# DLRM forward pass: two feature-interaction layers and a top MLP

A Trainium2 kernel in raw Bass, and a series of changes to it. Each change is traced through the code, then its result is given.

Pool gathers embedding rows from 32 tables. The kernel then walks 64 steps of 512 columns: ACT and DVE stage and split the features, PE transposes them into `pt`, ACT copies them to `xf` and `xs`, and SP bounces them through `x_dram` into the two halves of `xd`. In each step DVE multiplies pairs into five `zf` slots, ACT and DVE or Pool split at least half of them into high and low parts, and PE accumulates the layers in `py1` and `py2`. ACT applies the ReLUs, and the sums go into `acc1` and `acc2`, by DVE for steps below `GA` and by Pool after. `steps` unrolls steps 0 to 9, 62 and 63 and puts 10 to 61 in one `Fori` of two steps a turn; the engines are ordered by explicit semaphore counts, most of which `Step` computes.

## The inputs

The reference program's inputs, by name, type and shape:

~~~text
dense_ctx: float32 [512, 16]
ids: int32 [512, 32]
tbl_0: float32 [125000, 64]
tbl_1: float32 [125000, 64]
tbl_2: float32 [125000, 64]
tbl_3: float32 [1000, 64]
tbl_4: float32 [12500, 64]
tbl_5: float32 [12500, 64]
tbl_6: float32 [1250, 64]
tbl_7: float32 [12500, 64]
tbl_8: float32 [1250, 64]
tbl_9: float32 [1000, 64]
tbl_10: float32 [1000, 64]
tbl_11: float32 [1000, 64]
tbl_12: float32 [12500, 64]
tbl_13: float32 [1250, 64]
tbl_14: float32 [1250, 64]
tbl_15: float32 [1250, 64]
tbl_16: float32 [1000, 64]
tbl_17: float32 [12500, 64]
tbl_18: float32 [12500, 64]
tbl_19: float32 [12500, 64]
tbl_20: float32 [1250, 64]
tbl_21: float32 [1250, 64]
tbl_22: float32 [1250, 64]
tbl_23: float32 [1250, 64]
tbl_24: float32 [1000, 64]
tbl_25: float32 [1250, 64]
tbl_26: float32 [1250, 64]
tbl_27: float32 [1000, 64]
tbl_28: float32 [1000, 64]
tbl_29: float32 [1250, 64]
tbl_30: float32 [1250, 64]
tbl_31: float32 [1250, 64]
W_top1: float32 [208, 512]
b_top1: float32 [512]
W_top2: float32 [512, 256]
b_top2: float32 [256]
W_top3: float32 [256, 1]
L0_rec_w0: float32 [128, 1024]
L0_rec_b0: float32 [128]
L0_rec_w1: float32 [128, 2048]
L0_rec_b1: float32 [128]
~~~

## The kernel

This version passes the check below.

~~~python
from contextlib import ExitStack
import concourse.bass as bass
from concourse import mybir
import numpy as np
F32 = mybir.dt.float32
F32R = mybir.dt.float32r
I32 = mybir.dt.int32
ALU = mybir.AluOpType
ACT = mybir.ActivationFunctionType
AX_X = mybir.AxisListType.X
P = 128
B, F, D = 512, 32, 64
H = 64
NC = B // P
ND = 4
N = ND * P
G = NC * D // ND
GC = D // ND
T1, T2 = 4, 16
XROWS = 48
BAND = 2 * F + 3
SLOTS = 5
GA = 6
LOADS = 6
P_NAMES = ["P0", "P1"]
Q_NAMES = ["Q%d" % j for j in range(T2 // 2)]
FILLED = Q_NAMES[2:]
LAST = G - 1
MODES = {
    "A": dict(P0="V", P1="F", S="V", Q0="F", Q1="V", Q2="F", Q3="V", Q4="F", Q5="V", Q6="F", Q7="V"),
    "B": dict(P0="V", P1="P", S="V", Q0="P", Q1="V", Q2="P", Q3="P", Q4="V", Q5="P", Q6="F", Q7="P"),
}
V_LAG = 2
LEAD = 3
def mode(g, name):
    return MODES["A" if g < GA else "B"][name]
def pairs(g):
    return (P_NAMES if g < LAST else []) + (Q_NAMES if g >= 0 else [])
def events(kind, g):
    if kind in ("mult", "used"):
        return pairs(g)
    if kind == "hi":
        return [n for n in pairs(g) if mode(g, n) != "F"]
    if kind in ("lo_v", "lo_p"):
        return [n for n in pairs(g) if mode(g, n) == kind[-1].upper()]
    if kind in ("slo_v", "slo_p"):
        return ["S"] if g < LAST and mode(g, "S") == kind[-1].upper() else []
    if kind == "fill":
        return FILLED if g >= 0 else []
    raise ValueError(kind)
def back(g, name, by):
    at, rel = pairs(g).index(name) - by, 0
    while at < 0:
        rel -= 1
        if g + rel < -1:
            return None
        at += len(pairs(g + rel))
    return rel, pairs(g + rel)[at]
def slot(g, name):
    return (sum(len(pairs(i)) for i in range(-1, g)) + pairs(g).index(name)) % SLOTS
class Step:
    def __init__(self, g, reg=None, reg0=0):
        self.g, self.reg, self.reg0 = g, reg, reg0
    def affine(self, value, per):
        return value if self.reg is None else self.reg * (2 * per) + (value - per * self.reg0)
    def count(self, kind, rel=0, name=None):
        g = self.g + rel
        before = sum(len(events(kind, i)) for i in range(-1, g))
        own = events(kind, g)
        value = before + (len(own) if name is None else own.index(name) + 1)
        return self.affine(value, len(events(kind, self.g)))
    def nth(self, rel=0, per=1, off=0):
        return self.affine(per * (self.g + rel + 1) + off, per)
def need(eng, sem, value):
    if not isinstance(value, int) or value > 0:
        eng.wait_ge(sem, value)
def steps(eng, body):
    start, end = GA + 4, LAST - 1
    for g in range(start):
        body(Step(g))
    with eng.Fori(start // 2, end // 2) as turn:
        for u in range(2):
            body(Step(start + u, turn, start))
    for g in range(end, G):
        body(Step(g))
def view(t, offset, dims):
    whole = t[:]
    return bass.AP(tensor=whole.tensor, offset=offset, ap=[list(whole.ap[0])] + [list(d) for d in dims])
def dlrm_tower(nc, dense_ctx, ids, tables, W_top1, b_top1, W_top2, b_top2, W_top3, w0, b0, w1, b1,
               eye, band_const, out):
    with ExitStack() as ctx:
        def sb(name, shape, dt=F32):
            return ctx.enter_context(nc.sbuf_tensor(name, shape, dt))
        def sem(name):
            return ctx.enter_context(nc.semaphore(name))
        emb = sb("emb", [P, F, NC, D])
        idx = sb("idx", [P, NC, F], I32)
        wf = sb("wf", [P, T1 + T2, P])
        wh = sb("wh", [P, T1 + T2, P], F32R)
        wl = sb("wl", [P, T1 + T2, P], F32R)
        wSf = sb("wSf", [P, P])
        wS = sb("wS", [P, P], F32R)
        ident = sb("ident", [P, P])
        bandf = sb("bandf", [P, BAND])
        spread = sb("spread", [P, len(FILLED) * 2, P], F32R)
        bias0 = sb("bias0", [P, 1])
        bias1 = sb("bias1", [P, 1])
        xd = sb("xd", [P, 2, LOADS, N])
        xs = sb("xs", [P, 2, N], F32R)
        xf = sb("xf", [F, N])
        stage = sb("stage", [P, ND, 3, F])
        zf = sb("zf", [P, SLOTS, 2, N])
        zh = sb("zh", [P, SLOTS, 2, N], F32R)
        zl = sb("zl", [P, SLOTS, 2, N], F32R)
        zSf = sb("zSf", [P, N])
        zS = sb("zS", [P, 2, N], F32R)
        hid = sb("hid", [P, 2, N])
        dir1 = sb("dir1", [P, N])
        dir2 = sb("dir2", [P, 2, N])
        acc1 = sb("acc1", [P, NC, N])
        acc2 = sb("acc2", [P, NC, N])
        wt1a = sb("wt1a", [P, B])
        wt1b = sb("wt1b", [P, B])
        wt1c = sb("wt1c", [16, B])
        wt2 = sb("wt2", [P, 4, 256])
        wt3 = sb("wt3", [P, 2])
        bt1 = sb("bt1", [P, 4])
        bt2 = sb("bt2", [P, 2])
        dense = sb("dense", [P, NC, 16])
        denseT = sb("denseT", [16, B])
        xd_flat = xd[:].rearrange("p a t n -> p (a t n)")
        w0_twice = xd_flat[:, 0:2048]
        w0_ext = xd_flat[:, 2048:4096]
        w1_nat = xd_flat[:, 4096:6144]
        zf_flat = zf[:].rearrange("p a t n -> p (a t n)")
        w1_ext = zf_flat[:, 0:4096]
        sym = zf_flat[:, 4096:4096 + 512]
        sym16 = zf_flat[:, 4608:4608 + 128]
        acc2_flat = acc2[:].rearrange("p c n -> p (c n)")
        w1_rot = acc2_flat
        zsum1, zsum2 = zf_flat[:, 0:512], zf_flat[:, 512:1024]
        act1 = zf_flat[:, 1024:3072].rearrange("p (m n) -> p m n", m=4)
        act2 = zf_flat[:, 3072:4096].rearrange("p (m n) -> p m n", m=2)
        yrow = zf_flat[0:1, 4096:4608]
        px = ctx.enter_context(nc.psum_tensor("px", [P, 4, N], F32))
        py1 = ctx.enter_context(nc.psum_tensor("py1", [P, N], F32))
        py2 = ctx.enter_context(nc.psum_tensor("py2", [P, N], F32))
        pt = ctx.enter_context(nc.psum_tensor("pt", [P, ND, P], F32))
        pw = ctx.enter_context(nc.psum_tensor("pw", [P, N], F32))
        x_dram = nc.dram_tensor("x_dram", [2, XROWS, N], F32, kind="Internal").ap()
        ids_in = sem("ids_in")
        consts_in = sem("consts_in")
        cin_in = sem("cin_in")
        top_in = sem("top_in")
        gathered = [sem("gathered%d" % c) for c in range(NC)]
        zeroed = sem("zeroed")
        w_doubled = sem("w_doubled")
        w_turned = sem("w_turned")
        w_high = sem("w_high")
        w_low = sem("w_low")
        s_low = sem("s_low")
        stage_hi = sem("stage_hi")
        stage_lo = sem("stage_lo")
        turned = sem("turned")
        xf_ready = sem("xf_ready")
        xs_ready = sem("xs_ready")
        x_stored = sem("x_stored")
        x_loaded = [sem("x_loaded0"), sem("x_loaded1")]
        mult = sem("mult")
        hi = sem("hi")
        lo_v = sem("lo_v")
        lo_p = sem("lo_p")
        used = sem("used")
        fill = sem("fill")
        s_mult = sem("s_mult")
        s_hi = sem("s_hi")
        slo_v = sem("slo_v")
        slo_p = sem("slo_p")
        y1_ready = sem("y1_ready")
        hid_ready = sem("hid_ready")
        dir1_ready = sem("dir1_ready")
        dir2_ready = sem("dir2_ready")
        acc1_v, acc1_p = sem("acc1_v"), sem("acc1_p")
        acc2_v, acc2_p = sem("acc2_v"), sem("acc2_p")
        zsum_ready = sem("zsum_ready")
        dense_turned, dense_ready = sem("dense_turned"), sem("dense_ready")
        top_mm, top_act = sem("top_mm"), sem("top_act")
        y_ready, y_out = sem("y_ready"), sem("y_out")
        lo_sem = {"V": lo_v, "P": lo_p}
        lo_kind = {"V": "lo_v", "P": "lo_p"}
        def need_low(eng, st, rel, name):
            m = mode(st.g + rel, name)
            need(eng, lo_sem[m], st.count(lo_kind[m], rel, name))
        def need_s_low(eng, st, rel):
            if st.g + rel < -1:
                return
            if mode(st.g + rel, "S") == "V":
                need(eng, slo_v, st.count("slo_v", rel))
            else:
                need(eng, slo_p, st.count("slo_p", rel))
        def pair_tiles(name):
            t = 2 * int(name[1])
            return (t, t) if name[0] == "P" else (T1 + t, t)
        def need_acc1(eng, st, rel):
            if st.g + rel < GA:
                need(eng, acc1_v, st.nth(rel))
            else:
                need(eng, acc1_p, st.nth(rel, off=-GA))
        def need_acc2(eng, st, rel):
            if st.g + rel < GA:
                need(eng, acc2_v, st.nth(rel))
            else:
                need(eng, acc2_p, st.nth(rel, off=-GA))
        def chunk_sum(acc, st, rel):
            if st.reg is None:
                return acc[:, (st.g + rel) // GC, :]
            return acc[:, bass.ds(st.nth(rel - 1) // GC, 1), :].rearrange("p a n -> p (a n)")
        def add_dir2(eng, done, st, rel):
            eng.wait_ge(dir2_ready, st.nth(rel))
            s = chunk_sum(acc2, st, rel)
            if st.g + rel > 0:
                need_acc2(eng, st, rel - 1)
            eng.tensor_tensor(s, s, dir2[:, (st.g + rel) % 2, :], ALU.add).then_inc(done, 1)
        def add_dir1(eng, done, st):
            eng.wait_ge(dir1_ready, st.nth(1))
            s = chunk_sum(acc1, st, 0)
            if st.g > 0:
                need_acc1(eng, st, -1)
            eng.tensor_tensor(s, s, dir1[:], ALU.add).then_inc(done, 2)
        block = ctx.enter_context(nc.Block())
        @block.sync
        def _(sp):
            sp.dma_start(idx[:], ids.rearrange("(c p) f -> p c f", p=P)).then_inc(ids_in, 16)
            sp.dma_start(ident[:], eye).then_inc(consts_in, 16)
            sp.dma_start(bandf[:], band_const).then_inc(consts_in, 16)
            sp.dma_start(w0_twice[:, 0:1024], w0).then_inc(cin_in, 16)
            sp.dma_start(w0_twice[:, 1024:2048], w0).then_inc(cin_in, 16)
            sp.dma_start(w1_nat, w1).then_inc(cin_in, 16)
            sp.dma_start(bias0[:], b0.rearrange("(p a) -> p a", a=1)).then_inc(consts_in, 16)
            sp.dma_start(bias1[:], b1.rearrange("(p a) -> p a", a=1)).then_inc(consts_in, 16)
            for half in range(2):
                sp.dma_start(wt1a[H * half:H * half + H, :], W_top1[0:H, :]).then_inc(top_in, 16)
            sp.dma_start(wt1b[:], W_top1[H:H + P, :]).then_inc(top_in, 16)
            sp.dma_start(wt1c[:], W_top1[H + P:H + P + 16, :]).then_inc(top_in, 16)
            sp.dma_start(wt2[:], W_top2.rearrange("(k p) n -> p k n", p=P)).then_inc(top_in, 16)
            sp.dma_start(wt3[:], W_top3.rearrange("(k p) n -> p (k n)", p=P), allow_slow_non_contiguous=True).then_inc(top_in, 16)
            sp.dma_start(bt1[:], b_top1.rearrange("(k p) -> p k", p=P), allow_slow_non_contiguous=True).then_inc(top_in, 16)
            sp.dma_start(bt2[:], b_top2.rearrange("(k p) -> p k", p=P), allow_slow_non_contiguous=True).then_inc(top_in, 16)
            sp.dma_start(dense[:], dense_ctx.rearrange("(c p) n -> p c n", p=P)).then_inc(top_in, 16)
            def load_x(st, rel):
                s = (st.g + rel) % 2
                sp.wait_ge(xf_ready, st.nth(rel))
                sp.dma_start(x_dram[s, 0:F, :], xf[:]).then_inc(x_stored, 16)
                sp.dma_start(x_dram[s, F:XROWS, :], xf[0:XROWS - F, :]).then_inc(x_stored, 16)
                sp.wait_ge(x_stored, st.nth(rel, 32))
                src = x_dram[s]
                def rows(r, dj):
                    return bass.AP(tensor=src.tensor, offset=src.offset + r * N, ap=[[dj * N, 4], [N, F], [1, N]])
                tiles = [(4, rows(0, 0)), (5, rows(16, 0))] + [(t, rows(4 * t, 1)) for t in range(T1)]
                for t, ap in tiles:
                    sp.dma_start(xd[:, s, t, :], ap).then_inc(x_loaded[s], 16)
            sp.wait_ge(w_turned, 6)
            load_x(Step(0), 0)
            load_x(Step(1), 0)
            def step(st):
                if st.g + 2 < G:
                    load_x(st, 2)
            steps(sp, step)
            sp.wait_ge(y_ready, 1)
            sp.dma_start(out.rearrange("b a -> a b"), yrow).then_inc(y_out, 16)
            sp.wait_ge(y_out, 16)
        @block.gpsimd
        def _(pool):
            pool.wait_ge(ids_in, 16)
            for c in range(NC):
                for f in range(F):
                    pool.indirect_dma_start(
                        out=emb[:, f, c, :], out_offset=None, in_=tables[f],
                        in_offset=bass.IndirectOffsetOnAxis(ap=idx[:, c, f:f + 1], axis=0),
                    ).then_inc(gathered[c], 16)
            def low(st, rel, name):
                if mode(st.g + rel, name) != "P":
                    return
                s = slot(st.g + rel, name)
                pool.wait_ge(hi, st.count("hi", rel, name))
                pool.tensor_tensor(zl[:, s], zf[:, s], zh[:, s].bitcast(F32), ALU.subtract).then_inc(lo_p, 1)
            def step(st):
                if st.g < GA:
                    return
                for name in pairs(st.g):
                    low(st, 0, name)
                    if name == "P1" and mode(st.g, "S") == "P":
                        pool.wait_ge(s_hi, st.nth(1))
                        s = (st.g + 1) % 2
                        pool.tensor_tensor(zS[H:P, s], zSf[H:P], zS[H:P, s].bitcast(F32),
                                           ALU.subtract).then_inc(slo_p, 1)
                    if name == "Q2" and st.g > GA:
                        add_dir2(pool, acc2_p, st, -1)
                    if name == "Q6" and st.g % 2 == 0 and st.g < LAST:
                        add_dir1(pool, acc1_p, st)
            pool.wait_ge(acc1_v, GA)
            pool.wait_ge(acc2_v, GA)
            steps(pool, step)
            add_dir2(pool, acc2_p, Step(LAST), 0)
        @block.scalar
        def _(act):
            banks = [px[:, 0], px[:, 1], px[:, 2], px[:, 3], pw[:]]
            for b in range(5):
                act.wait_ge(w_turned, b + 1)
                dst = slice(4 * b, 4 * b + 4)
                act.activation(wh[:, dst].rearrange("p t n -> p (t n)"), banks[b], ACT.Copy).then_inc(w_high, 1)
                act.activation(wf[:, dst].rearrange("p t n -> p (t n)"), banks[b], ACT.Copy).then_inc(w_high, 1)
            act.wait_ge(w_turned, 6)
            act.activation(wS[:], pt[:, 0, :], ACT.Copy).then_inc(w_high, 1)
            act.activation(wSf[:], pt[:, 0, :], ACT.Copy).then_inc(w_high, 1)
            act.wait_ge(consts_in, 64)
            act.wait_ge(zeroed, 1)
            def stage_x(st, rel):
                if st.g + rel >= 1:
                    act.wait_ge(turned, st.nth(rel - 1))
                cols = emb[:].rearrange("p f c d -> p f (c d)")[:, :, bass.ds(st.nth(rel - 1, ND), ND)].rearrange("p f d -> p d f")
                act.activation(stage[:, :, 2, :], cols, ACT.Copy).then_inc(stage_hi, 1)
                act.activation(stage[:, :, 0, :].bitcast(F32R), cols, ACT.Copy).then_inc(stage_hi, 1)
            def copy_xf(st, rel):
                act.wait_ge(turned, st.nth(rel))
                if st.g + rel >= 1:
                    act.wait_ge(x_stored, st.nth(rel - 1, 32))
                act.activation(xf[:], pt[2 * F:3 * F].rearrange("p a n -> p (a n)"), ACT.Copy).then_inc(xf_ready, 1)
            def copy_xs(st, rel):
                if st.g + rel >= 2:
                    act.wait_ge(fill, st.count("fill", rel - 2))
                act.activation(xs[0:2 * F, (st.g + rel) % 2], pt[0:2 * F].rearrange("p a n -> p (a n)"),
                               ACT.Copy).then_inc(xs_ready, 1)
            def high(st, name):
                if mode(st.g, name) == "F":
                    return
                s = slot(st.g, name)
                act.wait_ge(mult, st.count("mult", 0, name))
                prev = back(st.g, name, SLOTS)
                if prev is not None:
                    act.wait_ge(used, st.count("used", *prev))
                act.activation(zh[:, s], zf[:, s], ACT.Copy).then_inc(hi, 1)
            def high_s(st):
                act.wait_ge(s_mult, st.nth(1))
                if st.g >= 1:
                    act.wait_ge(y1_ready, st.nth(-1))
                act.activation(zS[:, (st.g + 1) % 2], zSf[:], ACT.Copy).then_inc(s_hi, 1)
            def finish_1(st):
                s = (st.g + 1) % 2
                act.wait_ge(y1_ready, st.nth(1))
                if st.g >= 1:
                    act.wait_ge(mult, st.count("mult", -1, "Q7"))
                act.activation(hid[0:H, s], py1[0:H], ACT.Relu, bias=bias0[0:H]).then_inc(hid_ready, 1)
                act.activation(hid[H:P, s], py1[0:H], ACT.Relu, bias=bias0[0:H]).then_inc(hid_ready, 1)
                if s == 0 and st.g >= 1:
                    need_acc1(act, st, 0)
                act.activation(dir1[H * s:H * s + H], py1[H:P], ACT.Relu, bias=bias0[H:P]).then_inc(dir1_ready, 1)
            def finish_2(st, rel):
                act.wait_ge(used, st.count("used", rel, "Q7"))
                if st.g + rel >= 2:
                    need_acc2(act, st, rel - 2)
                act.activation(dir2[:, (st.g + rel) % 2], py2[:], ACT.Relu, bias=bias1[:]).then_inc(dir2_ready, 1)
            act.wait_ge(gathered[0], 16 * F)
            act.wait_ge(s_low, 3)
            for k in range(2):
                stage_x(Step(k), 0)
                copy_xf(Step(k), 0)
                copy_xs(Step(k), 0)
            start = Step(-1)
            for name in P_NAMES:
                high(start, name)
            high_s(start)
            finish_1(start)
            def step(st):
                if st.g == GA:
                    for c in range(1, NC):
                        act.wait_ge(gathered[c], 16 * F)
                for name in pairs(st.g):
                    high(st, name)
                    if name == "P1":
                        high_s(st)
                        if st.g + 2 < G:
                            stage_x(st, 2)
                    if name == "Q1" and st.g >= 1:
                        finish_2(st, -1)
                    if name == "Q4" and st.g < LAST:
                        finish_1(st)
                    if name == "Q6" and st.g + 2 < G:
                        copy_xf(st, 2)
                    if name == "Q7" and st.g + 2 < G:
                        copy_xs(st, 2)
            steps(act, step)
            finish_2(Step(LAST), 0)
            for m in range(4):
                act.wait_ge(top_mm, m + 1)
                act.activation(act1[:, m], px[:, m], ACT.Relu, bias=bt1[:, m:m + 1]).then_inc(top_act, 1)
            for m in range(2):
                act.wait_ge(top_mm, 4 + m + 1)
                act.activation(act2[:, m], (py1, py2)[m][:], ACT.Relu, bias=bt2[:, m:m + 1]).then_inc(top_act, 1)
            act.wait_ge(top_mm, 7)
            act.activation(yrow, pw[0:1, :], ACT.Copy).then_inc(y_ready, 1)
        @block.vector
        def _(dve):
            dve.memset(xs[2 * F:P].bitcast(F32), 0.0).then_inc(zeroed, 1)
            dve.memset(acc1[:], 0.0).then_inc(zeroed, 1)
            dve.wait_ge(cin_in, 48)
            dve.tensor_copy(w0_ext.rearrange("p (h a f) -> p h a f", a=2, f=F),
                            w0_twice[:, 0:1024].rearrange("p (h a f) -> p h a f", a=1, f=F)
                            .to_broadcast([P, F, 2, F])).then_inc(w_doubled, 1)
            dve.tensor_copy(w1_ext.rearrange("p (h a f) -> p h a f", a=2, f=F),
                            w1_nat.rearrange("p (h a f) -> p h a f", a=1, f=F)
                            .to_broadcast([P, H, 2, F])).then_inc(w_doubled, 1)
            dve.wait_ge(w_doubled, 2)
            straight = view(xd, 2048, [[1, 16], [2 * F + 1, F]])
            crossed = view(xd, 0, [[F, 16], [F + 1, F]])
            dve.tensor_tensor(sym.rearrange("p (r i) -> p r i", i=F), straight, crossed, ALU.add).then_inc(w_doubled, 1)
            dve.wait_ge(w_doubled, 3)
            dve.tensor_copy(sym[:, 0:F], view(xd, 2048, [[2 * F + 1, F]])).then_inc(w_doubled, 1)
            dve.tensor_copy(sym16.rearrange("p (j i) -> p j i", i=F),
                            view(xd, 2048 + 16, [[0, 4], [2 * F + 1, F]])).then_inc(w_doubled, 1)
            for odd in range(2):
                dve.tensor_copy(w1_rot[:, 1024 * odd:1024 * odd + 1024].rearrange("p (s u i) -> p s u i", u=2, i=F),
                                view(zf, odd, [[2, 16], [2 * F * F + 1, 2], [2 * F + 1, F]])).then_inc(w_doubled, 1)
            dve.wait_ge(consts_in, 64)
            t = 2 * int(FILLED[0][1])
            for dst, n, rot in ((0, 8 - t, 4 * t), (8 - t, 8, 1)):
                dve.tensor_copy(spread[:, dst:dst + n].rearrange("p t (j i) -> p t j i", i=F),
                                view(bandf, rot, [[4, n], [1, 4], [1, F]])).then_inc(w_doubled, 1)
            for b in range(5):
                dst = slice(4 * b, 4 * b + 4)
                dve.wait_ge(w_high, 2 * b + 2)
                dve.tensor_tensor(wl[:, dst], wf[:, dst], wh[:, dst].bitcast(F32), ALU.subtract).then_inc(w_low, 1)
            dve.wait_ge(w_high, 12)
            dve.tensor_tensor(wS[32:64], wSf[32:64], wS[32:64].bitcast(F32), ALU.subtract).then_inc(s_low, 1)
            dve.tensor_tensor(wS[96:128], wSf[96:128], wS[96:128].bitcast(F32), ALU.subtract).then_inc(s_low, 1)
            dve.wait_ge(top_in, 16 * 9)
            dve.wait_ge(s_low, 2)
            dve.wait_ge(dense_turned, 1)
            dve.tensor_copy(denseT[:], pt[0:16].rearrange("p a n -> p (a n)")).then_inc(s_low, 1)
            def stage_low(st, rel):
                dve.wait_ge(stage_hi, st.nth(rel, 2))
                dve.tensor_tensor(stage[:, :, 1, :], stage[:, :, 2, :], stage[:, :, 0, :],
                                  ALU.subtract).then_inc(stage_lo, 1)
            def slot_free(st, name):
                prev = back(st.g, name, SLOTS)
                if prev is None:
                    return
                if mode(st.g + prev[0], prev[1]) == "F":
                    dve.wait_ge(used, st.count("used", *prev))
                else:
                    need_low(dve, st, *prev)
            def products(st, name):
                s = slot(st.g, name)
                _, t = pair_tiles(name)
                slot_free(st, name)
                if name[0] == "P":
                    x = (st.g + 1) % 2
                    if name == "P0":
                        dve.wait_ge(x_loaded[x], st.nth(1, 8 * LOADS, 8 * LOADS * (1 - x)))
                    left, right = xd[:, x, t:t + 2, :], xd[:, x, 4:5, :]
                else:
                    if name == "Q0":
                        dve.wait_ge(hid_ready, st.nth(0, 2))
                    if name in FILLED:
                        dve.wait_ge(fill, st.count("fill", 0, name))
                        left = px[:, t % 4:t % 4 + 2, :]
                    else:
                        left = xd[:, st.g % 2, t:t + 2, :]
                    right = hid[:, st.g % 2:st.g % 2 + 1, :]
                dve.tensor_tensor(zf[:, s], left, right.to_broadcast([P, 2, N]), ALU.mult).then_inc(mult, 1)
            def products_s(st):
                x = (st.g + 1) % 2
                need_s_low(dve, st, -1)
                dve.tensor_tensor(zSf[:], xd[:, x, 5, :], xd[:, x, 4, :], ALU.mult).then_inc(s_mult, 1)
            def low(st, rel, name):
                if mode(st.g + rel, name) != "V":
                    return
                s = slot(st.g + rel, name)
                dve.wait_ge(hi, st.count("hi", rel, name))
                dve.tensor_tensor(zl[:, s], zf[:, s], zh[:, s].bitcast(F32), ALU.subtract).then_inc(lo_v, 1)
            def low_s(st):
                if mode(st.g, "S") == "V":
                    s = (st.g + 1) % 2
                    dve.wait_ge(s_hi, st.nth(1))
                    dve.tensor_tensor(zS[H:P, s], zSf[H:P], zS[H:P, s].bitcast(F32), ALU.subtract).then_inc(slo_v, 1)
            stage_low(Step(0), 0)
            stage_low(Step(1), 0)
            dve.wait_ge(w_turned, 6)
            dve.memset(acc2[:], 0.0).then_inc(zeroed, 1)
            dve.wait_ge(zeroed, 3)
            start = Step(-1)
            products(start, "P0")
            products(start, "P1")
            products_s(start)
            low_s(start)
            def step(st):
                for name in pairs(st.g):
                    products(st, name)
                    if name == "P1":
                        products_s(st)
                    behind = back(st.g, name, V_LAG)
                    if behind is not None:
                        low(st, *behind)
                    if name == "Q0" and st.g < LAST:
                        low_s(st)
                    if name == "Q1" and st.g + 2 < G:
                        stage_low(st, 2)
                    if name == "Q2" and 1 <= st.g <= GA:
                        add_dir2(dve, acc2_v, st, -1)
                    if name == "Q6" and st.g % 2 == 0 and st.g < GA:
                        add_dir1(dve, acc1_v, st)
            steps(dve, step)
            for name in pairs(LAST)[-V_LAG:]:
                low(Step(LAST), 0, name)
            dve.wait_ge(used, Step(LAST).count("used"))
            dve.wait_ge(acc1_p, G - GA)
            dve.tensor_reduce(zsum1.rearrange("p (c b) -> p c b", b=P),
                              acc1[:].rearrange("p c (d b) -> p c b d", d=ND), AX_X, ALU.add).then_inc(zsum_ready, 1)
            dve.wait_ge(acc2_p, G - GA)
            dve.tensor_reduce(zsum2.rearrange("p (c b) -> p c b", b=P),
                              acc2[:].rearrange("p c (d b) -> p c b d", d=ND), AX_X, ALU.add).then_inc(zsum_ready, 1)
        @block.tensor
        def _(pe):
            pe.wait_ge(consts_in, 64)
            pe.wait_ge(w_doubled, 9)
            banks = [px[:, 0], px[:, 1], px[:, 2], px[:, 3], pw[:]]
            for t in range(T1 + T2):
                src = sym[:, P * t:P * t + P] if t < T1 else w1_rot[:, P * (t - T1):P * (t - T1) + P]
                tr = pe.transpose(banks[t // 4][:, P * (t % 4):P * (t % 4) + P], src, ident[:])
                if t % 4 == 3:
                    tr.then_inc(w_turned, 1)
            pe.transpose(pt[:, 0, :], sym16, ident[:]).then_inc(w_turned, 1)
            pe.wait_ge(top_in, 16 * 9)
            pe.wait_ge(s_low, 2)
            for c in range(NC):
                tr = pe.transpose(pt[0:16, c, :], dense[:, c, :], ident[:])
            tr.then_inc(dense_turned, 1)
            def turn_x(st, rel):
                pe.wait_ge(stage_lo, st.nth(rel))
                if st.g + rel >= 1:
                    pe.wait_ge(xs_ready, st.nth(rel - 1))
                for d in range(ND):
                    tr = pe.transpose(pt[0:3 * F, d, :], stage[:, d].rearrange("p a f -> p (a f)"), ident[:])
                tr.then_inc(turned, 1)
            def fill_x(st, name):
                _, t = pair_tiles(name)
                if name == FILLED[0]:
                    pe.wait_ge(xs_ready, st.nth(0))
                if name in FILLED[:2]:
                    if st.g >= 1:
                        pe.wait_ge(mult, st.count("mult", -1, FILLED[FILLED.index(name) - 2]))
                else:
                    pe.wait_ge(mult, st.count("mult", 0, FILLED[FILLED.index(name) - 2]))
                for h in range(2):
                    mm = pe.matmul(px[:, (t + h) % 4, :], spread[:, t + h - 2 * int(FILLED[0][1])], xs[:, st.g % 2],
                                   start=True, stop=True)
                mm.then_inc(fill, 1)
            def layer(st, name):
                s = slot(st.g, name)
                w, _ = pair_tiles(name)
                bank = py1 if name[0] == "P" else py2
                first, last = name in ("P0", "Q0"), name == "Q7"
                if name == "P0" and st.g >= 0:
                    pe.wait_ge(dir1_ready, st.nth(0))
                if name == "Q0" and st.g >= 1:
                    pe.wait_ge(dir2_ready, st.nth(-1))
                if mode(st.g, name) == "F":
                    pe.wait_ge(mult, st.count("mult", 0, name))
                    for h in range(2):
                        mm = pe.matmul(bank[:], wf[:, w + h], zf[:, s, h], start=first and h == 0, stop=last and h == 1)
                else:
                    pe.wait_ge(hi, st.count("hi", 0, name))
                    for h in range(2):
                        pe.matmul(bank[:], wh[:, w + h], zh[:, s, h], start=first and h == 0, stop=False)
                        pe.matmul(bank[:], wl[:, w + h], zh[:, s, h], start=False, stop=False)
                    need_low(pe, st, 0, name)
                    for h in range(2):
                        mm = pe.matmul(bank[:], wh[:, w + h], zl[:, s, h], start=False, stop=last and h == 1)
                mm.then_inc(used, 1)
            def layer_s(st):
                need_s_low(pe, st, 0)
                pe.matmul(py1[:], wS[:], zS[:, (st.g + 1) % 2], start=False, stop=True).then_inc(y1_ready, 1)
            pe.wait_ge(zeroed, 2)
            pe.wait_ge(s_low, 3)
            turn_x(Step(0), 0)
            pe.wait_ge(xf_ready, 1)
            turn_x(Step(1), 0)
            pe.wait_ge(w_low, 5)
            start = Step(-1)
            layer(start, "P0")
            layer(start, "P1")
            layer_s(start)
            def step(st):
                names = pairs(st.g)
                order = (P_NAMES + Q_NAMES)
                for name in order:
                    at = order.index(name) + LEAD
                    if name == "P0":
                        for early in order[:at + 1]:
                            if early in FILLED:
                                fill_x(st, early)
                    elif at < len(order) and order[at] in FILLED:
                        fill_x(st, order[at])
                    if name in names:
                        layer(st, name)
                    if name == "P1" and st.g < LAST:
                        layer_s(st)
                    if name == "Q1" and st.g + 2 < G:
                        turn_x(st, 2)
            steps(pe, step)
            pe.wait_ge(zsum_ready, 2)
            for m in range(4):
                cols = slice(P * m, P * m + P)
                pe.matmul(px[:, m], wt1a[:, cols], zsum1, start=True, stop=False)
                pe.matmul(px[:, m], wt1b[:, cols], zsum2, start=False, stop=False)
                pe.matmul(px[:, m], wt1c[:, cols], denseT[:], start=False, stop=True).then_inc(top_mm, 1)
            for m in range(2):
                for k in range(4):
                    if m == 0:
                        pe.wait_ge(top_act, k + 1)
                    mm = pe.matmul((py1, py2)[m][:], wt2[:, k, P * m:P * m + P], act1[:, k], start=k == 0, stop=k == 3)
                mm.then_inc(top_mm, 1)
            for k in range(2):
                pe.wait_ge(top_act, 4 + k + 1)
                mm = pe.matmul(pw[0:1, :], wt3[:, k:k + 1], act2[:, k], start=k == 0, stop=k == 1)
            mm.then_inc(top_mm, 1)
_SMALL = ["W_top1", "b_top1", "W_top2", "b_top2", "W_top3", "L0_rec_w0", "L0_rec_b0", "L0_rec_w1", "L0_rec_b1"]
_INS = ["dense_ctx", "ids"] + ["tbl_%d" % f for f in range(F)] + _SMALL
def kernel(**inputs):
    import concourse.bacc as _bacc
    from concourse.bass_utils import run_bass_kernel_spmd as _run
    nc = _bacc.Bacc("TRN2", target_bir_lowering=False, num_devices=1)
    arrays, args = {}, {}
    given = {name: np.ascontiguousarray(inputs[name]) for name in _INS}
    given["eye"] = np.eye(P, dtype=np.float32)
    row, col = np.arange(P)[:, None], np.arange(BAND)[None, :]
    given["band"] = ((row < 2 * F) & (row % F == col % F)).astype(np.float32)
    for name, a in given.items():
        arrays["in_" + name] = a
        args[name] = nc.dram_tensor("in_" + name, a.shape, mybir.dt.from_np(a.dtype), kind="ExternalInput").ap()
    out = nc.dram_tensor("out_0", (B, 1), F32, kind="ExternalOutput").ap()
    dlrm_tower(nc, args["dense_ctx"], args["ids"], [args["tbl_%d" % f] for f in range(F)],
               *[args[name] for name in _SMALL], args["eye"], args["band"], out)
    r = _run(nc, [arrays], core_ids=[0])
    return r.results[0]["out_0"]
~~~

## The check

Each version is built for the chip and then run in the instruction-level simulator with its race detector on. The run must end, and the outputs must be finite and agree with the reference within bounds. A version can fail by a data race (a PSUM bank conflict among them), a semaphore race, a deadlock, NaN or inf, wrong values, a read of memory that it has not written, or a refusal by the build. The simulator fills memory that was never written with NaN and refuses most reads of bytes that still belong to an earlier tile.

## Change 1, to the kernel above

~~~diff
--- before.py
+++ after.py
@@ -75,13 +75,17 @@
     if not isinstance(value, int) or value > 0:
         eng.wait_ge(sem, value)
 def steps(eng, body):
-    start, end = GA + 4, LAST - 1
-    for g in range(start):
+    def loop(start, end):
+        with eng.Fori(start // 2, end // 2) as turn:
+            for u in range(2):
+                body(Step(start + u, turn, start))
+    for g in range(2):
         body(Step(g))
-    with eng.Fori(start // 2, end // 2) as turn:
-        for u in range(2):
-            body(Step(start + u, turn, start))
-    for g in range(end, G):
+    loop(2, GA)
+    for g in range(GA, GA + 2):
+        body(Step(g))
+    loop(GA + 2, LAST - 1)
+    for g in range(LAST - 1, G):
         body(Step(g))
 def view(t, offset, dims):
     whole = t[:]
~~~

The single dynamic loop in `steps` becomes two, over steps 2 to `GA - 1` and `GA + 2` to `LAST - 2`, with the remaining steps unrolled. Two things are to be checked: whether `dir2` is free before `finish_2` rewrites it on every turn of the first loop, and whether the semaphore `need_acc2` selects when the second loop is traced reaches the count awaited on every turn.

`dir2` has two halves, and `finish_2(st, -1)` in step g writes half (g - 1) % 2. Traced at g = 2, `if st.g + rel >= 2:` is false, so steps 2 and 4 carry no `need_acc2`. Step 2 writes half 1 for the first time. Step 4 replaces what `add_dir2` read in step 2, but first waits for `used` of step 3's `Q7`. DVE issues that product after its own wait in step 3's `add_dir2` for `acc2_v` of 2, the completion of that read. The odd step keeps its wait, for 1 and 3, so `dir2` is free.

The second loop is traced at g = 8, where `need_acc2(act, st, rel - 2)` sees 8 - 3 = 5, below `GA`, and selects `acc2_v`. The awaited count is 2 × turn - 2: 6 at turn 4, 8 at turn 5. DVE adds only under `1 <= st.g <= GA`, six times; Pool adds to `acc2_p`. In step 10 ACT waits for a count nobody raises, `dir2_ready` stays at 9, PE's `Q0` awaits 10, and the other engines stop behind these two.

Verdict: it deadlocks.

Result: the version deadlocked.

~~~text
DeadlockException: Deadlock detected!
simulate(): machine quiescent with 8 timeline(s) still parked — deadlock:
  The program has branches, so an instruction said to be still to come may never run.
  Core 0: ACT is stuck at I-1177 (Activation, kernel.py:366): acc2_v (Sem138) is 6 and must be >= 8. Everything found on this core that adds to it has run; DVE I-1752 (TensorTensor, kernel.py:227) is the last in program order.
  Core 0: SP is stuck at I-179 (DMACopy, kernel.py:257): xf_ready (Sem117) is 12 and must be >= 13. ACT I-1211 (Activation, kernel.py:332) adds 1 on each pass of its loop, and ACT is stuck in that loop at I-1177; 1 more instruction would add to it.
[cut]
~~~

## Change 2, to the kernel above

~~~diff
--- before.py
+++ after.py
@@ -483,8 +483,8 @@
                     s = (st.g + 1) % 2
                     dve.wait_ge(s_hi, st.nth(1))
                     dve.tensor_tensor(zS[H:P, s], zSf[H:P], zS[H:P, s].bitcast(F32), ALU.subtract).then_inc(slo_v, 1)
-            stage_low(Step(0), 0)
-            stage_low(Step(1), 0)
+            for k in range(3):
+                stage_low(Step(k), 0)
             dve.wait_ge(w_turned, 6)
             dve.memset(acc2[:], 0.0).then_inc(zeroed, 1)
             dve.wait_ge(zeroed, 3)
@@ -503,8 +503,8 @@
                         low(st, *behind)
                     if name == "Q0" and st.g < LAST:
                         low_s(st)
-                    if name == "Q1" and st.g + 2 < G:
-                        stage_low(st, 2)
+                    if name == "Q0" and st.g + 3 < G:
+                        stage_low(st, 3)
                     if name == "Q2" and 1 <= st.g <= GA:
                         add_dir2(dve, acc2_v, st, -1)
                     if name == "Q6" and st.g % 2 == 0 and st.g < GA:
@@ -523,7 +523,7 @@
         def _(pe):
             pe.wait_ge(consts_in, 64)
             pe.wait_ge(w_doubled, 9)
-            banks = [px[:, 0], px[:, 1], px[:, 2], px[:, 3], pw[:]]
+            banks = [px[:, 0], px[:, 1], px[:, 2], px[:, 3], pw]
             for t in range(T1 + T2):
                 src = sym[:, P * t:P * t + P] if t < T1 else w1_rot[:, P * (t - T1):P * (t - T1) + P]
                 tr = pe.transpose(banks[t // 4][:, P * (t % 4):P * (t % 4) + P], src, ident[:])
~~~

The vector engine runs `stage_low` three steps ahead instead of two, with a third call before the loop, and the tensor engine's `banks` list holds `pw` instead of `pw[:]`. Two things are to be checked: whether slicing `pw` directly gives the transposes the same destination, and whether every `stage_hi` count awaited by `stage_low` is reached without work the vector engine issues later.

`pw` is allocated as `[P, N]`, and only t = 16 to 19 reach `banks[4]`. The expression there slices all rows and columns `P * (t % 4)` to `P * (t % 4) + P`, so `pw` and `pw[:]` both give 128 partitions by the same 128 columns. The last matmul already slices the tensor directly, as `pw[0:1, :]`. The destination is unchanged.

`stage_low(Step(2), 0)` waits for `stage_hi` of 2 × 3 = 6. ACT adds two per `stage_x` and calls it before its steps for k = 0 and 1 only, which gives 4. Its third call is in step 0 after `P1`, behind `high(start, "P0")`, which waits for `mult` of 1. The first add to `mult` is `products(start, "P0")`, placed after all three `stage_low` calls on DVE's queue. DVE needs ACT's third staging, and ACT needs DVE's first product; PE waits for `hi` behind both.

A second fault, `stage_low(st, 3)` at step 0's `Q0` awaiting 8 while ACT reaches 8 only past step 0's `Q1` product, lies behind this stop.

Verdict: it deadlocks.

Result: the version deadlocked.

~~~text
DeadlockException: Deadlock detected!
simulate(): machine quiescent with 38 timeline(s) still parked — deadlock:
  core 0 I-1554: parked on SemWait { wait: SyncWait { sync_type: semaphore, id: 114, ant_name: Some("stage_hi"), wait_mode: sem_ge_imm, wait_value: Some(6), wait_reg: None }, receive_overhead_ns: 7 }
  core 0 I-1556: parked on DeviceAcquire { device: Engine { engine: DVE, component: WAIT_STAGE }, role: OTHER, parts: DeviceParts { mask: 65535, mode: 0 } }
  core 0 I-1558: parked on DeviceAcquire { device: Engine { engine: DVE, component: WAIT_STAGE }, role: OTHER, parts: DeviceParts { mask: 65535, mode: 0 } }
  core 0 I-2324: parked on DeviceAcquire { device: Engine { engine: PE, component: WAIT_STAGE }, role: OTHER, parts: DeviceParts { mask: 65535, mode: 0 } }
[cut]
~~~

## Change 3, to the kernel above

~~~diff
--- before.py
+++ after.py
@@ -249,6 +249,8 @@
             sp.dma_start(dense[:], dense_ctx.rearrange("(c p) n -> p c n", p=P)).then_inc(top_in, 16)
             def load_x(st, rel):
                 s = (st.g + rel) % 2
+                if st.g + rel >= 2:
+                    sp.wait_ge(x_loaded[s], st.nth(rel - 2, 8 * LOADS, 8 * LOADS * (1 - s)))
                 sp.wait_ge(xf_ready, st.nth(rel))
                 sp.dma_start(x_dram[s, 0:F, :], xf[:]).then_inc(x_stored, 16)
                 sp.dma_start(x_dram[s, F:XROWS, :], xf[0:XROWS - F, :]).then_inc(x_stored, 16)
~~~

From the third load onward, `load_x` waits on `x_loaded[s]` for the loads of two steps earlier before it stores `xf` into `x_dram[s]`. Two things are to be checked: whether the awaited value equals the total of `x_loaded[s]` after those loads for both values of `s`, in unrolled and looped steps, and whether the added wait leaves the `xf_ready` and `x_stored` chain free of a cycle.

Each `load_x` puts `LOADS` = 6 DMAs of 16 on `x_loaded[s]`, 96 in all, and each half is loaded every second step. With h the step two earlier, the awaited value is 48(h + 1) + 48(1 - s). For s = 0 this is 96(h/2 + 1): 96 at h = 0, 192 at h = 2. For s = 1 it is 96(h + 1)/2: 96 at h = 1. Both equal everything issued on that semaphore so far, so no later DMA can fill the count. In `Fori`, `affine` adds 2 × 48 = 96 a turn, and the even start 10 keeps s fixed.

SP issued those loads itself two calls earlier, and the Trainium skill's DMA page says that DMA engines do not wait on semaphores, so the count needs no other engine. `copy_xf` for step k waits for `x_stored` of 32k, the stores up to step k - 1, also issued already. The products ahead of it in step k - 2 need loads only up to step k - 1. Nothing that leads to `xf_ready` of k + 1 needs load k, so no cycle forms.

Verdict: it passes the check.

Result: the version passed the check.

## Change 4, on top of change 3

~~~diff
--- before.py
+++ after.py
@@ -249,12 +249,12 @@
             sp.dma_start(dense[:], dense_ctx.rearrange("(c p) n -> p c n", p=P)).then_inc(top_in, 16)
             def load_x(st, rel):
                 s = (st.g + rel) % 2
-                if st.g + rel >= 2:
-                    sp.wait_ge(x_loaded[s], st.nth(rel - 2, 8 * LOADS, 8 * LOADS * (1 - s)))
                 sp.wait_ge(xf_ready, st.nth(rel))
                 sp.dma_start(x_dram[s, 0:F, :], xf[:]).then_inc(x_stored, 16)
                 sp.dma_start(x_dram[s, F:XROWS, :], xf[0:XROWS - F, :]).then_inc(x_stored, 16)
                 sp.wait_ge(x_stored, st.nth(rel, 32))
+                if st.g + rel >= 2:
+                    sp.wait_ge(mult, st.count("mult", rel - 2, "Q1"))
                 src = x_dram[s]
                 def rows(r, dj):
                     return bass.AP(tensor=src.tensor, offset=src.offset + r * N, ap=[[dj * N, 4], [N, F], [1, N]])
~~~

The `x_loaded[s]` wait before the stores in `load_x` is removed, and a wait on `mult` for `Q1` of two steps earlier is placed before the loads into `xd`. Two things are to be checked: whether earlier loads have finished reading `x_dram[s]` when the stores overwrite it, and whether the awaited `mult` count follows every read of `xd[:, s]` that the new loads replace.

With k the step being loaded, the stores wait for `xf_ready` of k + 1, raised by `copy_xf`, which ACT issues after `Q6` of step k - 2. `Q5` is `V` or `P` in the two modes, so ACT has already passed the `mult` wait of that `Q5` in `high`. DVE issued that product after `P0` of step k - 3, which waits for `x_loaded[x]` of step k - 2 in full, 96 for k = 2. A full count means that those loads have landed, so the stores follow the reads of `x_dram[s]`.

`xd[:, s]` of step k - 2 is read by `P0`, `P1` and `products_s` of step k - 3, and by `Q0` and `Q1` of step k - 2; from `Q2` on, `left` is `px`. The awaited count is 10(k - 2) + 6, through that `Q1`, and DVE's queue is strict FIFO. `products_s` adds to `s_mult`, which `high_s` awaits before `s_hi`; `low_s` makes DVE wait for `s_hi` in step k - 3. The `Q5` count behind `xf_ready` already exceeds the awaited one, so SP cannot block here.

Verdict: it passes the check.

Result: the version passed the check.
